# Output staging rebuilt: per-duo stores from a two-slot result row in the DLRM tower kernel

A Trainium2 kernel in raw Bass, reviewed for correctness before it was run.

## The reference

~~~python
import numpy as np
import jax
import jax.numpy as jnp
def _softmax(x, axis=-1):
    return jax.nn.softmax(x, axis=axis)
def _gelu(x):
    return jax.nn.gelu(x, approximate=True)
def _silu(x):
    return jax.nn.silu(x)
def _sigmoid(x):
    return jax.nn.sigmoid(x)
def _layernorm(x, axis=-1, eps=1e-05):
    m = jnp.mean(x, axis=axis, keepdims=True)
    v = jnp.var(x, axis=axis, keepdims=True)
    return (x - m) / jnp.sqrt(v + eps)
def _scatter_add(tgt, idx, src, axis=0):
    return tgt.at[idx].add(src)
def _segment_sum(src, seg, n):
    return jax.ops.segment_sum(src, seg, n)
kernel_name = 'mk_dlrm_tower_d1_rec_r8_432acd'
def setup_inputs(seed: int=0):
    np.random.seed(seed)
    _w = jnp.asarray
    def _rec_inputs():
        import jax
        import jax.numpy as jnp
        _tk = jax.random.key(seed)
        ids = jnp.stack([jax.random.randint(jax.random.fold_in(_tk, 200 + f), (2048,), 0, v, jnp.int32) for f, v in enumerate([12500, 1250, 12500, 1000, 125000, 12500, 1250, 1250, 1250, 1000, 12500, 1250, 1000, 1250, 1000, 1250, 12500, 12500, 1000, 1250, 1000, 1250, 1000, 1250, 1000, 1250])], axis=1)
        tbl_0 = 0.05 * jax.random.normal(jax.random.fold_in(_tk, 500 + 0), (12500, 128), jnp.float32)
        tbl_1 = 0.05 * jax.random.normal(jax.random.fold_in(_tk, 500 + 1), (1250, 128), jnp.float32)
        tbl_2 = 0.05 * jax.random.normal(jax.random.fold_in(_tk, 500 + 2), (12500, 128), jnp.float32)
        tbl_3 = 0.05 * jax.random.normal(jax.random.fold_in(_tk, 500 + 3), (1000, 128), jnp.float32)
        tbl_4 = 0.05 * jax.random.normal(jax.random.fold_in(_tk, 500 + 4), (125000, 128), jnp.float32)
        tbl_5 = 0.05 * jax.random.normal(jax.random.fold_in(_tk, 500 + 5), (12500, 128), jnp.float32)
        tbl_6 = 0.05 * jax.random.normal(jax.random.fold_in(_tk, 500 + 6), (1250, 128), jnp.float32)
        tbl_7 = 0.05 * jax.random.normal(jax.random.fold_in(_tk, 500 + 7), (1250, 128), jnp.float32)
        tbl_8 = 0.05 * jax.random.normal(jax.random.fold_in(_tk, 500 + 8), (1250, 128), jnp.float32)
        tbl_9 = 0.05 * jax.random.normal(jax.random.fold_in(_tk, 500 + 9), (1000, 128), jnp.float32)
        tbl_10 = 0.05 * jax.random.normal(jax.random.fold_in(_tk, 500 + 10), (12500, 128), jnp.float32)
        tbl_11 = 0.05 * jax.random.normal(jax.random.fold_in(_tk, 500 + 11), (1250, 128), jnp.float32)
        tbl_12 = 0.05 * jax.random.normal(jax.random.fold_in(_tk, 500 + 12), (1000, 128), jnp.float32)
        tbl_13 = 0.05 * jax.random.normal(jax.random.fold_in(_tk, 500 + 13), (1250, 128), jnp.float32)
        tbl_14 = 0.05 * jax.random.normal(jax.random.fold_in(_tk, 500 + 14), (1000, 128), jnp.float32)
        tbl_15 = 0.05 * jax.random.normal(jax.random.fold_in(_tk, 500 + 15), (1250, 128), jnp.float32)
        tbl_16 = 0.05 * jax.random.normal(jax.random.fold_in(_tk, 500 + 16), (12500, 128), jnp.float32)
        tbl_17 = 0.05 * jax.random.normal(jax.random.fold_in(_tk, 500 + 17), (12500, 128), jnp.float32)
        tbl_18 = 0.05 * jax.random.normal(jax.random.fold_in(_tk, 500 + 18), (1000, 128), jnp.float32)
        tbl_19 = 0.05 * jax.random.normal(jax.random.fold_in(_tk, 500 + 19), (1250, 128), jnp.float32)
        tbl_20 = 0.05 * jax.random.normal(jax.random.fold_in(_tk, 500 + 20), (1000, 128), jnp.float32)
        tbl_21 = 0.05 * jax.random.normal(jax.random.fold_in(_tk, 500 + 21), (1250, 128), jnp.float32)
        tbl_22 = 0.05 * jax.random.normal(jax.random.fold_in(_tk, 500 + 22), (1000, 128), jnp.float32)
        tbl_23 = 0.05 * jax.random.normal(jax.random.fold_in(_tk, 500 + 23), (1250, 128), jnp.float32)
        tbl_24 = 0.05 * jax.random.normal(jax.random.fold_in(_tk, 500 + 24), (1000, 128), jnp.float32)
        tbl_25 = 0.05 * jax.random.normal(jax.random.fold_in(_tk, 500 + 25), (1250, 128), jnp.float32)
        _rk = jax.random.fold_in(_tk, 7)
        r_dense_output = -0.000520686 + 1.00062 * jax.random.normal(jax.random.fold_in(_rk, 101), (2048, 128), jnp.float32)
        W_top1 = 0.0405887 * jax.random.normal(jax.random.fold_in(_tk, 801), (607, 512), jnp.float32)
        W_top2 = 0.0441942 * jax.random.normal(jax.random.fold_in(_tk, 802), (512, 256), jnp.float32)
        W_top3 = 0.0625 * jax.random.normal(jax.random.fold_in(_tk, 803), (256, 1), jnp.float32)
        b_top1 = jnp.zeros((512,), jnp.float32)
        b_top2 = jnp.zeros((256,), jnp.float32)
        return (r_dense_output, ids, tbl_0, tbl_1, tbl_2, tbl_3, tbl_4, tbl_5, tbl_6, tbl_7, tbl_8, tbl_9, tbl_10, tbl_11, tbl_12, tbl_13, tbl_14, tbl_15, tbl_16, tbl_17, tbl_18, tbl_19, tbl_20, tbl_21, tbl_22, tbl_23, tbl_24, tbl_25, W_top1, b_top1, W_top2, b_top2, W_top3)
    r_dense_output, ids, tbl_0, tbl_1, tbl_2, tbl_3, tbl_4, tbl_5, tbl_6, tbl_7, tbl_8, tbl_9, tbl_10, tbl_11, tbl_12, tbl_13, tbl_14, tbl_15, tbl_16, tbl_17, tbl_18, tbl_19, tbl_20, tbl_21, tbl_22, tbl_23, tbl_24, tbl_25, W_top1, b_top1, W_top2, b_top2, W_top3 = _rec_inputs()
    def _L0_rec_setup():
        import jax, jax.numpy as jnp
        import numpy as np
        B, NUM_SPARSE, D = (2048, 26, 128)
        key = jax.random.key(seed)
        k1, k2 = jax.random.split(key)
        dense_output = jax.random.normal(k1, (B, D), dtype=jnp.float32)
        embeddings = jax.random.normal(k2, (B, NUM_SPARSE, D), dtype=jnp.float32)
        return {'dense_output': dense_output, 'embeddings': embeddings}
    _L0_rec_all = _L0_rec_setup()
    _L0_rec_in = {k: v for k, v in _L0_rec_all.items() if k in ()}
    del _L0_rec_all
    return {'r_dense_output': r_dense_output, 'ids': ids, 'tbl_0': tbl_0, 'tbl_1': tbl_1, 'tbl_2': tbl_2, 'tbl_3': tbl_3, 'tbl_4': tbl_4, 'tbl_5': tbl_5, 'tbl_6': tbl_6, 'tbl_7': tbl_7, 'tbl_8': tbl_8, 'tbl_9': tbl_9, 'tbl_10': tbl_10, 'tbl_11': tbl_11, 'tbl_12': tbl_12, 'tbl_13': tbl_13, 'tbl_14': tbl_14, 'tbl_15': tbl_15, 'tbl_16': tbl_16, 'tbl_17': tbl_17, 'tbl_18': tbl_18, 'tbl_19': tbl_19, 'tbl_20': tbl_20, 'tbl_21': tbl_21, 'tbl_22': tbl_22, 'tbl_23': tbl_23, 'tbl_24': tbl_24, 'tbl_25': tbl_25, 'W_top1': W_top1, 'b_top1': b_top1, 'W_top2': W_top2, 'b_top2': b_top2, 'W_top3': W_top3}
def reference(r_dense_output, ids, tbl_0, tbl_1, tbl_2, tbl_3, tbl_4, tbl_5, tbl_6, tbl_7, tbl_8, tbl_9, tbl_10, tbl_11, tbl_12, tbl_13, tbl_14, tbl_15, tbl_16, tbl_17, tbl_18, tbl_19, tbl_20, tbl_21, tbl_22, tbl_23, tbl_24, tbl_25, W_top1, b_top1, W_top2, b_top2, W_top3):
    import jax
    import jax.numpy as jnp
    def _L0_rec_ref(dense_output, embeddings):
        import jax, jax.numpy as jnp
        import numpy as np
        B, NUM_SPARSE, D = (2048, 26, 128)
        combined = jnp.concatenate([dense_output[:, None, :], embeddings], axis=1)
        interactions = jnp.einsum('bfd,bgd->bfg', combined, combined)
        F = combined.shape[1]
        iu, ju = jnp.triu_indices(F, k=1)
        interactions_flat = interactions[:, iu, ju]
        return jnp.concatenate([dense_output, interactions_flat], axis=1)
    e = jnp.stack([tbl_0[ids[:, 0]], tbl_1[ids[:, 1]], tbl_2[ids[:, 2]], tbl_3[ids[:, 3]], tbl_4[ids[:, 4]], tbl_5[ids[:, 5]], tbl_6[ids[:, 6]], tbl_7[ids[:, 7]], tbl_8[ids[:, 8]], tbl_9[ids[:, 9]], tbl_10[ids[:, 10]], tbl_11[ids[:, 11]], tbl_12[ids[:, 12]], tbl_13[ids[:, 13]], tbl_14[ids[:, 14]], tbl_15[ids[:, 15]], tbl_16[ids[:, 16]], tbl_17[ids[:, 17]], tbl_18[ids[:, 18]], tbl_19[ids[:, 19]], tbl_20[ids[:, 20]], tbl_21[ids[:, 21]], tbl_22[ids[:, 22]], tbl_23[ids[:, 23]], tbl_24[ids[:, 24]], tbl_25[ids[:, 25]]], axis=1)
    z = _L0_rec_ref(r_dense_output, e)
    z = z.reshape(z.shape[0], -1)
    h = jnp.concatenate([z, r_dense_output], axis=1)
    h = jnp.maximum(h @ W_top1 + b_top1, 0.0)
    h = jnp.maximum(h @ W_top2 + b_top2, 0.0)
    y = h @ W_top3
    return y
_drawn_inputs = setup_inputs
def setup_inputs(seed=0):
    import zlib
    import numpy as np
    out = dict(_drawn_inputs(seed))
    spreads = {'b_top1': (0.0, 0.1), 'b_top2': (0.0, 0.1)}
    factors = {}
    for name, (base, spread) in spreads.items():
        noise = np.random.default_rng([zlib.crc32(name.encode()), seed]).standard_normal(out[name].shape)
        drawn = base * np.exp(spread * noise) if base else spread * noise
        out[name] = jnp.asarray(drawn.astype(out[name].dtype))
    for name, factor in factors.items():
        out[name] = (out[name] * factor).astype(out[name].dtype)
    return out
~~~

## The kernel before

This version passed the check below.

~~~python
import concourse.bass as bass
from concourse import mybir
from contextlib import ExitStack
P = 128
D = 128
GROUP = 4
DUO = 2 * P
HOT_TABLES = ((1000, 8), (1250, 1))
ROWS_P = 125
def dlrm_program(nc, dense_pairs, dense_rows, gather_idx, hot_idx, gathered, small, W1_dense, W1_pairs,
                 b1, W2, b2, w3, out):
    f32, f32r, i32 = mybir.dt.float32, mybir.dt.float32r, mybir.dt.int32
    ALU = mybir.AluOpType
    ACT = mybir.ActivationFunctionType
    batch = out.shape[0]
    DUOS = batch // DUO
    NG, NS = len(gathered), len(small)
    F = 1 + NG + NS
    PAIR = 2
    M = PAIR * (F - 1)
    LANE = P // 2
    MT = LANE + M
    H1, H2 = W1_dense.shape[-1], W2.shape[-1]
    M1, M2 = H1 // P, H2 // P
    PARTS = M1 + M2 + 1
    TILES = 2 * DUOS
    T_GROUPS = TILES * NG // 4
    SLOTS = 5
    G_SIZE = 8
    G_FILLS = DUO // GROUP // G_SIZE
    TILE_J = P // GROUP
    DUO_J = DUO // GROUP
    TILE_FILLS = TILE_J // G_SIZE
    ET_RING = 3
    RING = 4
    ID_RING = 3
    SPREAD_P = ROWS_P // 16 * 16
    BANKS = 5
    TABLE_K = [table.shape[0] // ROWS_P for table in small]
    TABLE_BASE = [sum(TABLE_K[:t]) for t in range(NS)]
    K_KINDS = sorted(set(TABLE_K))
    ROW_BASE = {k: sum(x for x in K_KINDS if x < k) for k in K_KINDS}
    CHUNK_K = 4
    CHUNK_LIST = []
    for t, k in enumerate(TABLE_K):
        pieces = -(-k // CHUNK_K)
        ends = [k * (i + 1) // pieces for i in range(pieces)]
        CHUNK_LIST += [(t, start, end - start) for start, end in zip([0] + ends, ends)]
    CHUNKS = len(CHUNK_LIST)
    HOT_FILLS = -(-NS // 2)
    HEAD_IDS = {1: 1, 3: 2, 5: 3, 7: 4}
    FILL_FIRST = [min(c for c in range(CHUNKS) if CHUNK_LIST[c][0] // 2 == i) for i in range(HOT_FILLS)]
    FILL_LAST = [max(c for c in range(CHUNKS) if CHUNK_LIST[c][0] // 2 == i) for i in range(HOT_FILLS)]
    FIRST = -(-2 * NG // 4) * 4
    KP = 3
    PAIRS = KP * P
    COLUMNS = [range(c, min(c + 4, F)) for c in range(1, F, 4)]
    BLOCKS = [range(1, 3), range(3, 5)] + COLUMNS[1:]
    CUTS, block_base, rows_so_far = [], {}, 0
    for block in BLOCKS:
        n, first, left = len(block), 0, block[-1]
        block_base[block] = rows_so_far
        while left:
            kp, row = divmod(rows_so_far, P)
            many = min(left, (P - row) // n)
            CUTS.append((first, many, block, kp, row))
            first, left, rows_so_far = first + many, left - many, rows_so_far + many * n
    assert rows_so_far == PAIRS
    KP_CUTS = [sum(cut[3] == kp for cut in CUTS) for kp in range(KP)]
    TURNED = DUOS - 2
    def moves(d):
        return [("Z", d, i) for i in range(len(CUTS))] if d < TURNED else []
    def columns(d):
        return [("C", d, b) for b in range(len(COLUMNS))]
    def splits(d):
        return [("split", d, kp) for kp in range(KP)]
    def parts(d):
        return [("part", d, p) for p in range(PARTS)]
    HALVES = range(2 * DUOS + 1)
    WEIGHT = {"gram": 3, "hot": 2, "C": 1, "Z": 0, "split": 1, "part": 4}
    def spread(steps, among):
        total, passed, placed, mixed = sum(WEIGHT[x[0]] for x in among), 0, 0, []
        for x in among:
            mixed.append(x)
            passed += WEIGHT[x[0]]
            while placed < len(steps) and (placed + 1) * total <= passed * (len(steps) + 1):
                mixed.append(steps[placed])
                placed += 1
        return mixed + steps[placed:]
    def turns_of(h):
        return [("T", n) for n in range(T_GROUPS) if 4 * n // NG == h]
    def steps_of(h):
        d, late = divmod(h, 2)
        grams = [("gram", (h - 1) // 2, (h - 1) % 2 * TILE_FILLS + i) for i in range(TILE_FILLS)] if h else []
        if h == TILES:
            rest = parts(DUOS - 2)[M1:]
            return (rest[:1] + grams[:2] + rest[1:2] + grams[2:] + rest[2:] + columns(DUOS - 1) +
                    splits(DUOS - 1) + parts(DUOS - 1))
        turns = turns_of(h)
        hots = [("hot", d + late, c) for c in range(CHUNKS)] if d + late < DUOS else []
        if h == 0:
            return hots[:5] + spread(turns, hots[5:])
        hots = hots[:CHUNKS // 2] if late else hots[CHUNKS // 2:]
        steps = []
        for i in range(TILE_FILLS):
            steps += grams[i:i + 1] + hots[i:i + 1]
        left = hots[TILE_FILLS:]
        if h == TILES - 1:
            after = parts(d - 2)[M1:] + columns(d - 1) + splits(d - 1) + parts(d - 1)[:M1]
        elif late:
            after = spread(left, parts(d - 2)[M1:]) if d >= 2 else left
        elif d >= 2:
            after = splits(d - 2) + moves(d - 1) + left[:1] + spread(left[1:], parts(d - 2)[:M1])
        else:
            after = moves(d - 1) + left
        return spread(turns, steps + after)
    STEPS = [step for h in HALVES for step in steps_of(h)]
    def hot_fill(d, c):
        return ("hot", d, FILL_FIRST[CHUNK_LIST[c][0] // 2])
    def place_fills():
        ends = {hot_fill(*step[1:]) if step[0] == "hot" else step: i for i, step in enumerate(STEPS)}
        ended, used, filled, places = [-1] * BANKS, [0] * BANKS, [0] * BANKS, {}
        for i, step in enumerate(STEPS):
            if step[0] in ("gram", "Z") or (step[0] == "hot" and step[2] not in FILL_FIRST):
                continue
            if step[0] == "split" and step[1] < TURNED:
                continue
            bank = min(range(BANKS), key=lambda x: ended[x])
            assert ended[bank] < i
            filled[bank] += step[0] != "hot"
            places[step] = (bank, used[bank], filled[bank])
            used[bank] += 1
            ended[bank] = ends[step]
        return places
    PLACE = place_fills()
    def feature_and_tile(n, i):
        return (4 * n + i) % NG, (4 * n + i) // NG
    def gram_number(d, i):
        return d * G_FILLS + i
    def chunk_number(d, c):
        return d * CHUNKS + c
    ctx = ExitStack()
    with ctx:
        def sb(name, shape, dt):
            return ctx.enter_context(nc.sbuf_tensor(name, shape, dt))
        def pb(name, shape, dt):
            return ctx.enter_context(nc.psum_tensor(name, shape, dt))
        def sem(name):
            return ctx.enter_context(nc.semaphore(name))
        def sems(name, n):
            return [sem(f"{name}{i}") for i in range(n)]
        E = sb("E", [P, SLOTS, 4, D], f32)
        ET = sb("ET", [P, ET_RING, TILE_J, 2, F, PAIR], f32)
        tab_hi = sb("tab_hi", [P, sum(TABLE_K), D], f32r)
        tab_lo = sb("tab_lo", [P, sum(TABLE_K), D], f32r)
        one_hot = sb("one_hot", [P, RING, CHUNK_K, DUO], f32r)
        gidx = sb("gidx", [P, TILES * NG], i32)
        oidx = sb("oidx", [P, ID_RING, 2, DUO], i32)
        row_int = sb("row_int", [P, sum(K_KINDS)], i32)
        ident = sb("ident", [P, P], f32)
        second = sb("second", [P, 1], f32)
        S = sb("S", [P, F - 1, 2, DUO_J], f32)
        ZH = sb("ZH", [P, KP * H1 + 2 * H1], f32)
        Z = ZH[:, 0:KP * DUO].rearrange("p (k v j) -> p k v j", k=KP, v=GROUP)
        h1 = ZH[:, KP * DUO:(KP + M1) * DUO].rearrange("p (m n) -> p m n", m=M1)
        Zp = sb("Zp", [P, 2, KP, DUO], f32r)
        Zp_hi, Zp_lo = Zp[:, 0], Zp[:, 1]
        w1p_hi, w1p_lo = sb("w1p_hi", [P, KP, H1], f32r), sb("w1p_lo", [P, KP, H1], f32r)
        Zd = sb("Zd", [P, DUO], f32)
        dense = sb("dense", [P, 2, DUO], f32)
        w1d = sb("w1d", [P, H1], f32)
        h2 = sb("h2", [P, M2, DUO], f32)
        w2 = sb("w2", [P, M1, H2], f32)
        w3s = sb("w3s", [P, M2], f32)
        b1s, b2s = sb("b1s", [P, M1], f32), sb("b2s", [P, M2], f32)
        Y = sb("Y", [1, batch - DUO], f32)
        Y_last = oidx[0:1, 0, 0, :].bitcast(f32)
        psB = [pb(f"psB{i}", [P, 512], f32) for i in range(BANKS)]
        psR = pb("psR", [P, 512], f32)
        psG = [pb(f"psG{i}", [P, 512], f32) for i in range(2)]
        U = ET[:, (TILES - 3) % ET_RING].rearrange("p j h f s -> p (j h f s)")[:, 0:GROUP * PAIRS].rearrange(
            "p (v r) -> p v r", v=GROUP)
        raw_ET = ET[:, ET_RING - 1].rearrange("p j h f s -> p (j h f s)")
        raw_S, raw_w2 = S[:, :, :, :].rearrange("p f a j -> p (f a j)"), w2[:, :, :].rearrange("p k n -> p (k n)")
        raw_places = [(raw_ET, 0), (raw_ET, 1), (raw_ET, 2), (ZH, 0), (ZH, 1),
                      (raw_S, 0), (raw_S, 1), (raw_w2, 0), (raw_S[:, 2 * TABLE_K[0] * D:], 0)]
        def raw_table(h):
            tile, i = raw_places[h]
            return tile[0:ROWS_P, i * TABLE_K[h] * D:(i + 1) * TABLE_K[h] * D]
        def table_rows(tab, h):
            return tab[0:ROWS_P, TABLE_BASE[h]:TABLE_BASE[h] + TABLE_K[h]].rearrange("p k d -> p (k d)")
        raw_w1p = ZH[:, 0:KP * H1].rearrange("p (k n) -> p k n", k=KP)
        raw_w1d = ZH[:, KP * H1:].rearrange("p (a n) -> p a n", a=2)
        gidx_in = sems("gidx_in", 2)
        dense_in = sems("dense_in", 2)
        Zd_in = sem("Zd_in")
        oidx_in = sems("oidx_in", ID_RING)
        dense_out = sem("dense_out")
        table_in = sems("table_in", NS)
        w1d_in, w1p_in, weights_in = sem("w1d_in"), sem("w1p_in"), sem("weights_in")
        gathered_in = sems("gathered_in", SLOTS)
        Y_out = sem("Y_out")
        zeroed, ident_ready, row_id_ready = sem("zeroed"), sem("ident_ready"), sem("row_id_ready")
        row_int_ready, second_ready = sem("row_int_ready"), sem("second_ready")
        hi_ready, lo_ready = sem("hi_ready"), sem("lo_ready")
        w1d_ready, w1_hi_ready, w1_lo_ready = sem("w1d_ready"), sem("w1_hi_ready"), sem("w1_lo_ready")
        Z_in = sems("Z_in", KP)
        Zp_hi_ready, Zp_lo_ready = sem("Zp_hi_ready"), sem("Zp_lo_ready")
        bank_full, bank_out = sems("bank_full", BANKS), sems("bank_out", BANKS)
        G_full, G_first, G_out = sems("G_full", 2), sems("G_first", 2), sems("G_out", 2)
        G_cleared = sem("G_cleared")
        hot_full, hot_used = sems("hot_full", RING), sems("hot_used", RING)
        def wait_count(eng, sem_, count):
            if count > 0:
                eng.wait_ge(sem_, count)
        def wait_full(eng, fill):
            bank, _, filled = PLACE[fill]
            eng.wait_ge(bank_full[bank], filled)
            return psB[bank], bank_out[bank]
        def wait_empty(eng, fill):
            bank, used, _ = PLACE[fill]
            wait_count(eng, bank_out[bank], used)
            return psB[bank], bank_full[bank]
        def wait_out(eng, fill):
            bank, used, _ = PLACE[fill]
            eng.wait_ge(bank_out[bank], used + 1)
        def load_oidx(queue, n):
            d, first = n // HOT_FILLS, n % HOT_FILLS * 2
            many = min(2, NS - first)
            queue.dma_start(oidx[:, n % ID_RING, 0:many].rearrange("p t n -> p (t n)"),
                            hot_idx[d, first * DUO:(first + many) * DUO].partition_broadcast(P)
                            ).then_inc(oidx_in[n % ID_RING], 16)
        def load_next_oidx(queue, n):
            if n >= ID_RING:
                d, fill = divmod(n - ID_RING, HOT_FILLS)
                m = chunk_number(d, FILL_LAST[fill])
                queue.wait_ge(hot_full[m % RING], m // RING + 1)
            load_oidx(queue, n)
        def pairs_moved(d, i, v):
            first, many, block, kp, row = CUTS[i]
            at = v // PAIR * LANE + v % PAIR + PAIR * first
            return (Z[row:row + many * len(block), kp, v],
                    S[at:at + PAIR * many:PAIR, block[0] - 1:block[-1], d % 2, :])
        block = ctx.enter_context(nc.Block())
        @block.gpsimd
        def _(pool):
            for k in K_KINDS:
                nc.gpsimd.iota(row_int[:, ROW_BASE[k]:ROW_BASE[k] + k], pattern=[[1, k]], base=0,
                               channel_multiplier=k).then_inc(row_int_ready, 1)
            nc.gpsimd.memset(ident[:, :], 0.0).then_inc(zeroed, 1)
            pool.wait_ge(zeroed, 1)
            nc.gpsimd.affine_select(out=ident[:, :], in_=ident[:, :], compare_op=ALU.not_equal,
                                    fill=1.0, base=0, pattern=[[-1, P]],
                                    channel_multiplier=1).then_inc(ident_ready, 1)
            pool.wait_ge(ident_ready, 1)
            pool.wait_ge(gidx_in[0], 16)
            for n in range(T_GROUPS):
                if n == FIRST // 4:
                    pool.wait_ge(gidx_in[1], 16)
                if n >= SLOTS:
                    wait_full(pool, ("T", n - SLOTS))
                for i in range(4):
                    nc.gpsimd.indirect_dma_start(
                        E[:, n % SLOTS, i, :], None, gathered[feature_and_tile(n, i)[0]],
                        bass.IndirectOffsetOnAxis(ap=gidx[:, 4 * n + i:4 * n + i + 1], axis=0),
                    ).then_inc(gathered_in[n % SLOTS], 16)
        @block.sync
        def _(sp):
            def move_pairs(d, i):
                if i == 0:
                    for g in (gram_number(d, G_FILLS - 2), gram_number(d, G_FILLS - 1)):
                        sp.wait_ge(G_out[g % 2], g // 2 + 1)
                    sp.wait_ge(w1_lo_ready, 1)
                    wait_count(sp, Zp_lo_ready, KP * d)
                for v in range(GROUP):
                    to, pairs = pairs_moved(d, i, v)
                    sp.dma_start(to, pairs).then_inc(Z_in[CUTS[i][3]], 16)
            def load_dense(d):
                sp.dma_start(dense[:, d % 2], dense_pairs[d]).then_inc(dense_in[d % 2], 16)
            def load_table(h):
                rows = small[h].rearrange("(p k) d -> p (k d)", k=TABLE_K[h])
                for part in (slice(0, SPREAD_P), slice(SPREAD_P, ROWS_P)):
                    sp.dma_start(raw_table(h)[part], rows[part]).then_inc(table_in[h], 16)
            sp.dma_start(gidx[:, 0:FIRST], gather_idx[:, 0:FIRST]).then_inc(gidx_in[0], 16)
            load_oidx(sp, 0)
            for h in range(NS):
                load_table(h)
                if h == 2:
                    load_dense(0)
                if h in HEAD_IDS:
                    load_next_oidx(sp, HEAD_IDS[h])
            sp.dma_start(gidx[:, FIRST:], gather_idx[:, FIRST:]).then_inc(gidx_in[1], 16)
            load_dense(1)
            def load_weights():
                sp.wait_ge(lo_ready, NS)
                sp.dma_start(raw_w1d, W1_dense.rearrange("a p n -> p a n")).then_inc(w1d_in, 16)
                sp.dma_start(raw_w1p, W1_pairs.rearrange("(k p) n -> p k n", k=KP)).then_inc(w1p_in, 16)
                sp.dma_start(w2[:, :, :], W2.rearrange("(k p) n -> p k n", p=P)).then_inc(weights_in, 16)
                sp.dma_start(b1s[:, :], b1).then_inc(weights_in, 16)
                sp.dma_start(b2s[:, :], b2).then_inc(weights_in, 16)
                sp.dma_start(w3s[:, :], w3).then_inc(weights_in, 16)
                sp.dma_start(Zd[:, :], dense_rows[0]).then_inc(Zd_in, 16)
            for h in HALVES:
                for step in steps_of(h):
                    if step == ("hot", 0, FILL_LAST[HOT_FILLS + 1 - ID_RING]):
                        load_weights()
                    elif step[0] == "gram" and step[2] == G_FILLS - 1 and step[1] + 2 < DUOS:
                        sp.wait_ge(dense_out, step[1] + 1)
                        load_dense(step[1] + 2)
                    elif step[0] == "Z":
                        move_pairs(step[1], step[2])
            rows = out.rearrange("(a n) o -> a (n o)", a=1)
            last = batch - DUO
            wait_out(sp, ("part", DUOS - 2, PARTS - 1))
            sp.dma_start(rows[:, 0:last], Y[:, :]).then_inc(Y_out, 16)
            wait_out(sp, ("part", DUOS - 1, PARTS - 1))
            sp.dma_start(rows[:, last:], Y_last).then_inc(Y_out, 16)
            sp.wait_ge(Y_out, 16 * 2)
        @block.tensor
        def _(pe):
            def turn_gathered(n):
                pe.wait_ge(gathered_in[n % SLOTS], 64 * (n // SLOTS + 1))
                bank, full = wait_empty(pe, ("T", n))
                for i in range(4):
                    turned = nc.tensor.transpose(bank[:, i * P:(i + 1) * P],
                                                 E[:, n % SLOTS, i, :], ident[:, :])
                turned.then_inc(full, 1)
            def hot_chunk(d, c):
                m, bank = chunk_number(d, c), psB[PLACE[hot_fill(d, c)][0]]
                t, k0, many = CHUNK_LIST[c]
                if c in FILL_FIRST:
                    wait_empty(pe, hot_fill(d, c))
                if d == 0 and k0 == 0:
                    pe.wait_ge(hi_ready, t + 1)
                pe.wait_ge(hot_full[m % RING], m // RING + 1)
                for tab in (tab_hi, tab_lo):
                    if d == 0 and k0 == 0 and tab is tab_lo:
                        pe.wait_ge(lo_ready, t + 1)
                    for i in range(many):
                        product = nc.tensor.matmul(
                            bank[:, t % 2 * DUO:(t % 2 + 1) * DUO], tab[0:ROWS_P, TABLE_BASE[t] + k0 + i, :],
                            one_hot[0:ROWS_P, m % RING, i, :],
                            start=(k0 + i == 0 and tab is tab_hi),
                            stop=(k0 + i == TABLE_K[t] - 1 and tab is tab_lo))
                product.then_inc(hot_used[m % RING], 1)
            def wait_ET(tile):
                last = {}
                for fill in ([("T", n) for n in range(tile * NG // 4, ((tile + 1) * NG - 1) // 4 + 1)] +
                             [("hot", tile // 2, c) for c in FILL_FIRST]):
                    bank, used, _ = PLACE[fill]
                    last[bank] = max(last.get(bank, 0), used + 1)
                for bank, count in last.items():
                    pe.wait_ge(bank_out[bank], count)
                pe.wait_ge(dense_out, tile // 2 + 1)
            def gram_fill(d, i):
                g, tile = gram_number(d, i), 2 * d + i // TILE_FILLS
                if i % TILE_FILLS == 0:
                    wait_ET(tile)
                wait_count(pe, G_out[g % 2], g // 2)
                for a in range(G_SIZE):
                    j = i % TILE_FILLS * G_SIZE + a
                    for q in range(GROUP // PAIR):
                        two = ET[:, tile % ET_RING, j, q].rearrange("p f s -> p (f s)")
                        gram = nc.tensor.matmul(psG[g % 2][q * LANE:q * LANE + M, a * M:(a + 1) * M],
                                                two[:, 0:M], two[:, PAIR:], start=True, stop=True)
                gram.then_inc(G_full[g % 2], 1)
            def turn_columns(d, b):
                if b == 0:
                    for g in (gram_number(d, G_FILLS - 2), gram_number(d, G_FILLS - 1)):
                        pe.wait_ge(G_out[g % 2], g // 2 + 1)
                bank, full = wait_empty(pe, ("C", d, b))
                for i, c in enumerate(COLUMNS[b]):
                    turned = nc.tensor.transpose(bank[0:DUO_J, i * P:i * P + MT], S[0:MT, c - 1, d % 2, :],
                                                 ident[0:MT, 0:MT])
                turned.then_inc(full, 1)
            def turn_pairs(d, kp):
                if kp == 0:
                    last = {}
                    for b in range(len(COLUMNS)):
                        bank, used, _ = PLACE["C", d, b]
                        last[bank] = used + 1
                    for bank, count in last.items():
                        pe.wait_ge(bank_out[bank], count)
                bank, full = wait_empty(pe, ("split", d, kp))
                for v in range(GROUP):
                    turned = nc.tensor.transpose(bank[:, v * DUO_J:(v + 1) * DUO_J],
                                                 U[0:DUO_J, v, kp * P:(kp + 1) * P], ident[0:DUO_J, 0:DUO_J])
                turned.then_inc(full, 1)
            def perceptron_part(d, p):
                bank, full = wait_empty(pe, ("part", d, p))
                def written(other):
                    wait_out(pe, ("part", d, other))
                if p < M1:
                    cols = slice(p * P, (p + 1) * P)
                    if p == 0:
                        pe.wait_ge(Zd_in, 16 * (d + 1))
                    nc.tensor.matmul(bank[:, 0:DUO], w1d[:, cols], Zd[:, :], start=True, stop=False)
                    for kp in range(KP):
                        if p == 0:
                            if d < TURNED:
                                pe.wait_ge(Zp_lo_ready, KP * d + kp + 1)
                            else:
                                wait_out(pe, ("split", d, kp))
                        for w, z in ((w1p_hi, Zp_hi), (w1p_hi, Zp_lo), (w1p_lo, Zp_hi)):
                            layer = nc.tensor.matmul(bank[:, 0:DUO], w[:, kp, cols], z[:, kp, :],
                                                     start=False, stop=(kp == KP - 1 and w is w1p_lo))
                elif p < M1 + M2:
                    cols = slice((p - M1) * P, (p - M1 + 1) * P)
                    for q in range(M1):
                        if p == M1:
                            written(q)
                        layer = nc.tensor.matmul(bank[:, 0:DUO], w2[:, q, cols], h1[:, q, :],
                                                 start=(q == 0), stop=(q == M1 - 1))
                else:
                    for q in range(M2):
                        written(M1 + q)
                        layer = nc.tensor.matmul(bank[0:1, 0:DUO], w3s[:, q:q + 1], h2[:, q, :],
                                                 start=(q == 0), stop=(q == M2 - 1))
                layer.then_inc(full, 1)
            pe.wait_ge(ident_ready, 1)
            for h in HALVES:
                if h == 1:
                    pe.wait_ge(G_cleared, 2)
                if h == 4:
                    pe.wait_ge(weights_in, 16 * 4)
                    pe.wait_ge(w1d_ready, 1)
                    pe.wait_ge(w1_lo_ready, 1)
                for step in steps_of(h):
                    if step[0] == "T":
                        turn_gathered(step[1])
                    elif step[0] == "hot":
                        hot_chunk(step[1], step[2])
                    elif step[0] == "gram":
                        gram_fill(step[1], step[2])
                    elif step[0] == "C":
                        turn_columns(*step[1:])
                    elif step[0] == "split" and step[1] >= TURNED:
                        turn_pairs(*step[1:])
                    elif step[0] == "part":
                        perceptron_part(*step[1:])
        def gram_samples(g, q):
            return psG[g % 2][0:MT, 0:G_SIZE * M].rearrange("p (a f s) -> p f a s", a=G_SIZE, s=PAIR)[:, :, :, q]
        def gram_rows(d, i):
            return S[0:MT, :, d % 2, i * G_SIZE:(i + 1) * G_SIZE]
        def on_scalar(b):
            return b % 2 == 0
        def empty_columns(eng, d, b):
            bank, emptied = wait_full(eng, ("C", d, b))
            for block in BLOCKS:
                if block[0] not in COLUMNS[b]:
                    continue
                n, high, base = len(block), block[-1], block_base[block]
                at = block[0] - COLUMNS[b][0]
                turned = bank[0:DUO_J, at * P:(at + n) * P].rearrange(
                    "p (c h f s) -> p h s f c", c=n, h=2, s=PAIR)[:, :, :, 0:high]
                rows = U[0:DUO_J, :, base:base + n * high].rearrange("p (h s) (f c) -> p h s f c", h=2, c=n)
                copied = nc.scalar.copy(rows, turned) if eng is nc.scalar else nc.vector.tensor_copy(rows, turned)
            copied.then_inc(emptied, 1)
        def pairs_as_rows(d, kp):
            return Z[:, kp].rearrange("p v j -> p (v j)") if d < TURNED else psB[PLACE["split", d, kp][0]][:, 0:DUO]
        def empty_part(eng, d, p):
            bank, emptied = wait_full(eng, ("part", d, p))
            if p == PARTS - 1:
                done = nc.scalar.copy(Y[:, d * DUO:(d + 1) * DUO] if d < DUOS - 1 else Y_last, bank[0:1, 0:DUO])
            else:
                bias = b1s[:, p:p + 1] if p < M1 else b2s[:, p - M1:p - M1 + 1]
                dst = h1[:, p, :] if p < M1 else h2[:, p - M1, :]
                if eng is nc.scalar:
                    done = nc.scalar.activation(dst, bank[:, 0:DUO], ACT.Relu, bias=bias)
                else:
                    done = nc.vector.tensor_scalar(dst, bank[:, 0:DUO], bias, 0.0, ALU.add, ALU.max)
            done.then_inc(emptied, 1)
        @block.scalar
        def _(act):
            def round_table(h):
                act.wait_ge(table_in[h], 32)
                nc.scalar.copy(table_rows(tab_hi, h), raw_table(h)).then_inc(hi_ready, 1)
            def round_W1():
                act.wait_ge(w1p_in, 16)
                nc.scalar.copy(w1p_hi[:, :, :], raw_w1p).then_inc(w1_hi_ready, 1)
            def features(tile, f, n):
                return ET[:, tile % ET_RING].rearrange("p j h f s -> p f j h s")[:, f:f + n]
            def empty_gathered(n):
                bank, emptied = wait_full(act, ("T", n))
                if 4 * n % (2 * NG) < 4:
                    place_dense(4 * n // (2 * NG))
                for tile in sorted({feature_and_tile(n, i)[1] for i in range(4)}):
                    places = [i for i in range(4) if feature_and_tile(n, i)[1] == tile]
                    i, many = places[0], len(places)
                    copied = nc.scalar.copy(
                        features(tile, 1 + feature_and_tile(n, i)[0], many),
                        bank[:, i * P:(i + many) * P].rearrange(
                            "p (f j h s) -> p f j h s", f=many, h=2, s=PAIR))
                copied.then_inc(emptied, 1)
            def place_dense(d):
                act.wait_ge(dense_in[d % 2], 16 * (d // 2 + 1))
                for half in range(2):
                    placed = nc.scalar.copy(ET[:, (2 * d + half) % ET_RING, :, :, 0],
                                            dense[:, d % 2, half * P:(half + 1) * P].rearrange(
                                                "p (j h s) -> p j h s", h=2, s=PAIR))
                placed.then_inc(dense_out, 1)
            def empty_hot(d, c):
                m, bank = chunk_number(d, c), PLACE[hot_fill(d, c)][0]
                act.wait_ge(hot_used[m % RING], m // RING + 1)
                first = CHUNK_LIST[c][0] // 2 * 2
                many = min(2, NS - first)
                for half in range(2):
                    copied = nc.scalar.copy(
                        features(2 * d + half, 1 + NG + first, many),
                        psB[bank][:, 0:many * DUO].rearrange(
                            "p (f t j h s) -> p t f j h s", f=many, t=2, h=2, s=PAIR)[:, half])
                copied.then_inc(bank_out[bank], 1)
            def empty_gram_first(d, i):
                g = gram_number(d, i)
                act.wait_ge(G_full[g % 2], g // 2 + 1)
                nc.scalar.copy(gram_rows(d, i), gram_samples(g, 0)).then_inc(G_first[g % 2], 1)
            def round_pairs(d, kp):
                if d < TURNED:
                    act.wait_ge(Z_in[kp], 16 * GROUP * KP_CUTS[kp] * (d + 1))
                else:
                    wait_full(act, ("split", d, kp))
                if kp == 0 and d:
                    wait_full(act, ("part", d - 1, M1 - 1))
                nc.scalar.copy(Zp_hi[:, kp, :], pairs_as_rows(d, kp)).then_inc(Zp_hi_ready, 1)
            def load_Zd(d):
                wait_full(act, ("part", d - 1, M1 - 1))
                act.dma_start(Zd[:, :], dense_rows[d]).then_inc(Zd_in, 16)
            for h in range(2):
                round_table(h)
            rounded_tables = 2
            for h in HALVES:
                if h == 1:
                    act.wait_ge(lo_ready, NS)
                if h == 2:
                    round_W1()
                    act.wait_ge(w1d_ready, 1)
                if h == 4:
                    act.wait_ge(weights_in, 16 * 4)
                    act.wait_ge(w1_lo_ready, 1)
                for step in steps_of(h):
                    if step[0] == "T":
                        empty_gathered(step[1])
                    elif step[0] == "hot":
                        if step[1] == 0 and step[2] % 2 == 0 and rounded_tables < NS:
                            round_table(rounded_tables)
                            rounded_tables += 1
                        if step[2] in FILL_LAST:
                            empty_hot(step[1], step[2])
                            n = step[1] * HOT_FILLS + FILL_LAST.index(step[2]) + ID_RING
                            if max(HEAD_IDS.values()) < n < DUOS * HOT_FILLS:
                                load_next_oidx(act, n)
                    elif step[0] == "gram":
                        empty_gram_first(step[1], step[2])
                    elif step[0] == "C" and on_scalar(step[2]):
                        empty_columns(nc.scalar, *step[1:])
                    elif step[0] == "split":
                        round_pairs(*step[1:])
                    elif step[0] == "part" and step[2] % 2 == 0:
                        empty_part(nc.scalar, *step[1:])
                        if step[2] == M1 and step[1] + 1 < DUOS:
                            load_Zd(step[1] + 1)
        @block.vector
        def _(dve):
            def build_one_hot(m):
                d, c = m // CHUNKS, m % CHUNKS
                t, k0, many = CHUNK_LIST[c]
                n = d * HOT_FILLS + t // 2
                if c in FILL_FIRST:
                    dve.wait_ge(oidx_in[n % ID_RING], 16 * (n // ID_RING + 1))
                wait_count(dve, hot_used[m % RING], m // RING)
                row = ROW_BASE[TABLE_K[t]] + k0
                ids = oidx[0:ROWS_P, n % ID_RING, t % 2, :].unsqueeze(1).to_broadcast([ROWS_P, many, DUO])
                rows = psR[0:ROWS_P, row:row + many].unsqueeze(2).to_broadcast([ROWS_P, many, DUO])
                nc.vector.tensor_tensor(one_hot[0:ROWS_P, m % RING, 0:many], ids, rows,
                                        ALU.is_equal).then_inc(hot_full[m % RING], 1)
            def split_table(h):
                dve.wait_ge(hi_ready, h + 1)
                nc.vector.tensor_tensor(table_rows(tab_lo, h), raw_table(h), table_rows(tab_hi, h).bitcast(f32),
                                        ALU.subtract).then_inc(lo_ready, 1)
            def split_W1():
                dve.wait_ge(w1d_in, 16)
                nc.vector.tensor_tensor(w1d[:, :], raw_w1d[:, 0, :], raw_w1d[:, 1, :],
                                        ALU.add).then_inc(w1d_ready, 1)
                dve.wait_ge(w1_hi_ready, 1)
                nc.vector.tensor_tensor(w1p_lo[:, :, :], raw_w1p, w1p_hi[:, :, :].bitcast(f32),
                                        ALU.subtract).then_inc(w1_lo_ready, 1)
            def empty_gram(d, i):
                g = gram_number(d, i)
                dve.wait_ge(G_first[g % 2], g // 2 + 1)
                mine = second[0:MT, :].bitcast(i32).unsqueeze(2).to_broadcast([MT, F - 1, G_SIZE])
                nc.vector.copy_predicated(gram_rows(d, i), mine, gram_samples(g, 1)).then_inc(G_out[g % 2], 1)
            def split_pairs(d, kp):
                dve.wait_ge(Zp_hi_ready, KP * d + kp + 1)
                split = nc.vector.tensor_tensor(Zp_lo[:, kp, :], pairs_as_rows(d, kp),
                                                Zp_hi[:, kp, :].bitcast(f32), ALU.subtract)
                split.then_inc(Zp_lo_ready if d < TURNED else bank_out[PLACE["split", d, kp][0]], 1)
            for psum in psG:
                nc.vector.memset(psum[:, :], 0.0).then_inc(G_cleared, 1)
            dve.wait_ge(ident_ready, 1)
            nc.vector.tensor_reduce(second[:, :], ident[:, :].rearrange("p (x s) -> p x s", s=PAIR)[:, :, 1],
                                    mybir.AxisListType.X, ALU.add).then_inc(second_ready, 1)
            dve.wait_ge(second_ready, 1)
            dve.wait_ge(row_int_ready, len(K_KINDS))
            nc.vector.tensor_copy(psR[:, 0:sum(K_KINDS)], row_int[:, :]).then_inc(row_id_ready, 1)
            dve.wait_ge(row_id_ready, 1)
            for m in range(RING):
                build_one_hot(m)
                if m % 2:
                    split_table(m // 2)
            built_tables = 2
            for h in HALVES:
                if h == 2:
                    split_W1()
                for step in steps_of(h):
                    if step[0] == "hot":
                        m = chunk_number(step[1], step[2]) + RING
                        if m < DUOS * CHUNKS:
                            build_one_hot(m)
                        if step[1] == 0 and step[2] % 2 == 0 and built_tables < NS:
                            split_table(built_tables)
                            built_tables += 1
                    elif step[0] == "gram":
                        empty_gram(step[1], step[2])
                    elif step[0] == "C" and not on_scalar(step[2]):
                        empty_columns(nc.vector, *step[1:])
                    elif step[0] == "split":
                        split_pairs(*step[1:])
                    elif step[0] == "part" and step[2] % 2 == 1:
                        empty_part(nc.vector, *step[1:])
_TABLES = 26
def kernel(**inputs):
    import numpy as _np
    import concourse.bacc as _bacc
    from concourse import mybir as _mybir
    from concourse.bass_utils import run_bass_kernel_spmd as _run
    x = {name: _np.asarray(a) for name, a in inputs.items()}
    batch = x["ids"].shape[0]
    small = [t for rows, many in HOT_TABLES
             for t in [t for t in range(_TABLES) if x[f"tbl_{t}"].shape[0] == rows][:many]]
    gathered = [t for t in range(_TABLES) if t not in small]
    duos = batch // DUO
    ids = x["ids"].reshape(duos, GROUP, 2, 32, _TABLES).transpose(0, 2, 3, 1, 4)
    ids = ids.reshape(duos, 2, P, _TABLES)
    gather_idx = ids[:, :, :, gathered].transpose(2, 0, 1, 3).reshape(P, duos * len(gathered) * 2)
    hot_idx = ids[:, :, :, small].reshape(duos, DUO, len(small)).transpose(0, 2, 1)
    dense = x["r_dense_output"].reshape(duos, DUO, D)
    dense_rows = dense.transpose(0, 2, 1)
    dense_pairs = dense.reshape(duos, GROUP, DUO // GROUP, D).transpose(0, 3, 2, 1).reshape(duos, D, DUO)
    order = [0] + [1 + t for t in gathered + small]
    F = len(order)
    first = _np.cumsum([0] + [F - 1 - a for a in range(F)])
    W1 = x["W_top1"]
    blocks = [(1, 3), (3, 5)] + [(c, min(c + 4, F)) for c in range(5, F, 4)]
    rows = []
    for low, high in blocks:
        for f in range(high - 1):
            for c in range(low, high):
                a, b = sorted((order[f], order[c]))
                rows.append(W1[128 + int(first[a]) + b - a - 1] if f < c else _np.zeros_like(W1[0]))
    arrays = {
        "dense_pairs": dense_pairs,
        "dense_rows": dense_rows,
        "gather_idx": gather_idx,
        "hot_idx": hot_idx.reshape(duos, len(small) * DUO),
        "W1_dense": _np.stack([W1[:128], W1[-128:]]),
        "W1_pairs": _np.stack(rows),
        "b1": x["b_top1"].reshape(-1, 128).T,
        "W2": x["W_top2"],
        "b2": x["b_top2"].reshape(-1, 128).T,
        "w3": x["W_top3"].reshape(-1, 128).T,
    }
    for t in range(_TABLES):
        arrays[f"tbl_{t}"] = x[f"tbl_{t}"]
    arrays = {name: _np.ascontiguousarray(a) for name, a in arrays.items()}
    nc = _bacc.Bacc("TRN2", target_bir_lowering=False, num_devices=1)
    aps = {name: nc.dram_tensor(name, a.shape, _mybir.dt.from_np(a.dtype), kind="ExternalInput").ap()
           for name, a in arrays.items()}
    out = nc.dram_tensor("out", (batch, 1), _mybir.dt.float32, kind="ExternalOutput").ap()
    dlrm_program(nc, aps["dense_pairs"], aps["dense_rows"], aps["gather_idx"], aps["hot_idx"],
                 [aps[f"tbl_{t}"] for t in gathered], [aps[f"tbl_{t}"] for t in small],
                 aps["W1_dense"], aps["W1_pairs"], aps["b1"], aps["W2"], aps["b2"], aps["w3"], out)
    result = _run(nc, [arrays], core_ids=[0])
    return result.results[0]["out"]
~~~

## The change

The change shrinks the on-chip result row from nearly the whole batch to two slots of 256 values and removes the last duo's borrowed space in `oidx`. Each duo's results are stored as soon as its last perceptron part is copied out, so the stores overlap later work instead of waiting for the end. The scalar engine waits on the store semaphore before it writes a slot again, and the sync engine waits for all eight stores at the end.

~~~diff
--- before.py
+++ after.py
@@ -172,10 +172,9 @@
         h2 = sb("h2", [P, M2, DUO], f32)
         w2 = sb("w2", [P, M1, H2], f32)
         w3s = sb("w3s", [P, M2], f32)
         b1s, b2s = sb("b1s", [P, M1], f32), sb("b2s", [P, M2], f32)
-        Y = sb("Y", [1, batch - DUO], f32)
-        Y_last = oidx[0:1, 0, 0, :].bitcast(f32)
+        Y = sb("Y", [1, 2, DUO], f32)
         psB = [pb(f"psB{i}", [P, 512], f32) for i in range(BANKS)]
         psR = pb("psR", [P, 512], f32)
         psG = [pb(f"psG{i}", [P, 512], f32) for i in range(2)]
         U = ET[:, (TILES - 3) % ET_RING].rearrange("p j h f s -> p (j h f s)")[:, 0:GROUP * PAIRS].rearrange(
@@ -280,8 +279,12 @@
             def load_table(h):
                 rows = small[h].rearrange("(p k) d -> p (k d)", k=TABLE_K[h])
                 for part in (slice(0, SPREAD_P), slice(SPREAD_P, ROWS_P)):
                     sp.dma_start(raw_table(h)[part], rows[part]).then_inc(table_in[h], 16)
+            def store_rows(d):
+                wait_out(sp, ("part", d, PARTS - 1))
+                sp.dma_start(out[d * DUO:(d + 1) * DUO].rearrange("(a n) o -> a (n o)", a=1),
+                             Y[:, d % 2]).then_inc(Y_out, 16)
             sp.dma_start(gidx[:, 0:FIRST], gather_idx[:, 0:FIRST]).then_inc(gidx_in[0], 16)
             load_oidx(sp, 0)
             for h in range(NS):
                 load_table(h)
@@ -306,17 +309,13 @@
                         load_weights()
                     elif step[0] == "gram" and step[2] == G_FILLS - 1 and step[1] + 2 < DUOS:
                         sp.wait_ge(dense_out, step[1] + 1)
                         load_dense(step[1] + 2)
+                    elif step[0] == "part" and step[2] == PARTS - 1:
+                        store_rows(step[1])
                     elif step[0] == "Z":
                         move_pairs(step[1], step[2])
-            rows = out.rearrange("(a n) o -> a (n o)", a=1)
-            last = batch - DUO
-            wait_out(sp, ("part", DUOS - 2, PARTS - 1))
-            sp.dma_start(rows[:, 0:last], Y[:, :]).then_inc(Y_out, 16)
-            wait_out(sp, ("part", DUOS - 1, PARTS - 1))
-            sp.dma_start(rows[:, last:], Y_last).then_inc(Y_out, 16)
-            sp.wait_ge(Y_out, 16 * 2)
+            sp.wait_ge(Y_out, 16 * DUOS)
         @block.tensor
         def _(pe):
             def turn_gathered(n):
                 pe.wait_ge(gathered_in[n % SLOTS], 64 * (n // SLOTS + 1))
@@ -460,9 +459,11 @@
             return Z[:, kp].rearrange("p v j -> p (v j)") if d < TURNED else psB[PLACE["split", d, kp][0]][:, 0:DUO]
         def empty_part(eng, d, p):
             bank, emptied = wait_full(eng, ("part", d, p))
             if p == PARTS - 1:
-                done = nc.scalar.copy(Y[:, d * DUO:(d + 1) * DUO] if d < DUOS - 1 else Y_last, bank[0:1, 0:DUO])
+                if d >= 2:
+                    eng.wait_ge(Y_out, 16 * (d - 1))
+                done = nc.scalar.copy(Y[:, d % 2], bank[0:1, 0:DUO])
             else:
                 bias = b1s[:, p:p + 1] if p < M1 else b2s[:, p - M1:p - M1 + 1]
                 dst = h1[:, p, :] if p < M1 else h2[:, p - M1, :]
                 if eng is nc.scalar:
~~~

## The check

The check is the build for the chip, then a run in the instruction-level simulator with its race detector on. The run must end, and the outputs must be finite and agree with the reference within bounds. The ways it can end:

A. it passes
B. a data race: two accesses to the same memory (SBUF, PSUM or DRAM) that nothing orders, a PSUM bank conflict among them
C. a semaphore race: a wait that different increments can meet, or an increment or clear that is not ordered with a wait and can change what the wait sees
D. deadlock or hang: instructions wait on each other for ever, whether the build finds the cycle, the simulator stops, or the run times out
E. NaN or inf turns up in an output or on the way
F. wrong values: finite, but they differ from the reference by more than the check allows
G. a read of memory that was never written or still holds another tile's data, or an access out of bounds
H. the build refuses the kernel: no space, an operand or instruction that the hardware rules do not allow, or a check of the builder such as low-precision accumulation
I. the chip stops the program with an error

## The review, before the run

With batch 2048 and `DUO` 256, `DUOS` is 8. `PARTS` is 4 + 2 + 1 = 7, so the output part is p = 6, which is even and always runs on the scalar engine.

**Y slots and `Y_out` (greatest risk).** The scalar engine writes `Y[:, d % 2]`, and the sync queue's DMA reads it.
- Write before read is ordered by `wait_out(sp, ("part", d, PARTS - 1))`. The `bank_out` increment sits on the copy itself, and each bank is refilled only after the previous emptying, so `used + 1` names one increment.
- Read before the next write rests on `eng.wait_ge(Y_out, 16 * (d - 1))`. For duo d this is meant to say that stores 0 to d-2 have landed.

All eight stores increment the one semaphore `Y_out`, so the question is whether store d-1 can be in flight while store d-2 is unfinished. Take d = 2, where the wait is for 16:
- The scalar engine writes slot 0 for duo 0, and sync issues store 0.
- It writes slot 1 for duo 1 with no `Y_out` wait, since `if d >= 2` is false. Sync then issues store 1.
- Between the two stores, sync waits only on `G_out`, `dense_out`, `w1_lo_ready`, `Zp_lo_ready` and the part's `bank_out`. None of these depends on store 0 having completed.
- The scalar engine then waits for 16 while stores 0 and 1 may together contribute up to 32.

The same holds for every later d. The part copy for d-1 waited only for stores up to d-3, so neither store d-2 nor store d-1 has been waited for on `Y_out` at the wait for 16·(d-1).

The Trainium skill's page "DMA: Bandwidth & Descriptors" says a DMA's 16 counts come from up to 16 engines that finish independently. It also says two in-flight DMAs sharing a semaphore can satisfy the earlier threshold together, and that one queue does not order completion. The wait therefore does not prove that slot d % 2 has been read.

In practice a duo probably lasts much longer than a 1 KiB store, so the values would come out right. A race detector that works by ordering will still see store 1's increment unordered with the wait for 16.

The rest of the kernel avoids this pattern. `gidx_in` and `dense_in` are pairs, `oidx_in` is a ring, and `table_in` has one semaphore per table. `weights_in` is waited on only at its full 64. The old `Y_out` was waited on only at its full 32.

**Final wait.** `sp.wait_ge(Y_out, 16 * DUOS)` asks for 128, and eight stores give 128. As a full count it is sound.

**Step coverage.** The odd halves 5 to 13 hold parts 4 to 6 of duos 0 to 4, half 15 holds duo 5's, and half 16 holds duos 6 and 7. Each (d, 6) appears once, so there are eight stores.

**Deadlock.** Sync now blocks inside the step loop, but it follows the same step order as the scalar engine. Store d waits on a copy at the same step, whose inputs come from earlier steps. The scalar wait at d needs store d-2, issued many steps earlier. `load_dense` and `move_pairs` are delayed but never needed before their own step. No cycle found.

**Shapes and bounds.** `out[d * DUO:(d + 1) * DUO]` rearranged with a=1 is [1, 256], and `Y[:, d % 2]` is [1, 256] f32. DRAM ranges are disjoint. Y falls from 1792 to 512 floats, so space is easier.

**Uninitialised reads.** Each store follows a full write of its slot.

**`oidx`.** Dropping `Y_last` removes an alias and adds none.

**Numerics and PSUM.** Matmuls, bank placement and weights are unchanged.

The place that deserves the least trust is the `Y_out` wait in `empty_part`. A semaphore per slot, with a wait for that slot's own count, would close it.

Chances: A 9%, B 6%, C 80%, D 2%, E 0.5%, F 1%, G 0.5%, H 0.5%, I 0.5%.

Forecast: C.

## The result

The version failed with a semaphore race.

~~~text
SemaphoreRace: Activation (I-5289) waits for semaphore $126 Y_out >= 16, which can be met by SP (I-1072) (incremented it to 16) and also by SP (I-1120) (incremented it to 32): on hardware the wait may pass after either.
~~~

## The repair

A later version passed the same check. Against the failing version:

~~~diff
--- before.py
+++ after.py
@@ -173,7 +173,7 @@
         w2 = sb("w2", [P, M1, H2], f32)
         w3s = sb("w3s", [P, M2], f32)
         b1s, b2s = sb("b1s", [P, M1], f32), sb("b2s", [P, M2], f32)
-        Y = sb("Y", [1, 2, DUO], f32)
+        Y = sb("Y", [1, DUO], f32)
         psB = [pb(f"psB{i}", [P, 512], f32) for i in range(BANKS)]
         psR = pb("psR", [P, 512], f32)
         psG = [pb(f"psG{i}", [P, 512], f32) for i in range(2)]
@@ -283,7 +283,7 @@
             def store_rows(d):
                 wait_out(sp, ("part", d, PARTS - 1))
                 sp.dma_start(out[d * DUO:(d + 1) * DUO].rearrange("(a n) o -> a (n o)", a=1),
-                             Y[:, d % 2]).then_inc(Y_out, 16)
+                             Y[:, :]).then_inc(Y_out, 16)
             sp.dma_start(gidx[:, 0:FIRST], gather_idx[:, 0:FIRST]).then_inc(gidx_in[0], 16)
             load_oidx(sp, 0)
             for h in range(NS):
@@ -460,9 +460,9 @@
         def empty_part(eng, d, p):
             bank, emptied = wait_full(eng, ("part", d, p))
             if p == PARTS - 1:
-                if d >= 2:
-                    eng.wait_ge(Y_out, 16 * (d - 1))
-                done = nc.scalar.copy(Y[:, d % 2], bank[0:1, 0:DUO])
+                if d:
+                    eng.wait_ge(Y_out, 16 * d)
+                done = nc.scalar.copy(Y[:, :], bank[0:1, 0:DUO])
             else:
                 bias = b1s[:, p:p + 1] if p < M1 else b2s[:, p - M1:p - M1 + 1]
                 dst = h1[:, p, :] if p < M1 else h2[:, p - M1, :]
~~~

## Which parts matter

Each of these was run through the same check:

- only the part of the repair at lines 176 to 176 (from `Y = sb("Y", [1, 2, DUO], f32)`) of the failing version: was refused by the build ("AssertionError: in_.size() = 1, out.size() = 256 in_.shape = (1,), out.shape = (1, 256) /   line 680, in kernel: dlrm_program(nc, aps["dense_pairs"], aps["dense_rows"], aps["gather_idx"], aps["hot_idx"], /   line 266, in dlrm_program: @block.sync")
- only the part of the repair at lines 286 to 286 (from `Y[:, d % 2]).then_inc(Y_out, 16)`) of the failing version: was refused by the build ("AssertionError: in_.size() = 512, out.size() = 256 in_.shape = (1, 2, 256), out.shape = (1, 256) /   line 680, in kernel: dlrm_program(nc, aps["dense_pairs"], aps["dense_rows"], aps["gather_idx"], aps["hot_idx"], /   line 266, in dlrm_program: @block.sync")
- only the part of the repair at lines 463 to 465 (from `if d >= 2:`) of the failing version: was refused by the build ("AssertionError: tensor_copy free size mismatch: AP[0] has 512 elements per partition, AP[1] has 256 elements per partition /   line 680, in kernel: dlrm_program(nc, aps["dense_pairs"], aps["dense_rows"], aps["gather_idx"], aps["hot_idx"], /   line 474, in dlrm_program: @block.scalar")
- the repair without its part at lines 176 to 176 (from `Y = sb("Y", [1, 2, DUO], f32)`) of the failing version: was refused by the build ("AssertionError: in_.size() = 512, out.size() = 256 in_.shape = (1, 2, 256), out.shape = (1, 256) /   line 680, in kernel: dlrm_program(nc, aps["dense_pairs"], aps["dense_rows"], aps["gather_idx"], aps["hot_idx"], /   line 266, in dlrm_program: @block.sync")
- the repair without its part at lines 286 to 286 (from `Y[:, d % 2]).then_inc(Y_out, 16)`) of the failing version: was refused by the build ("AssertionError: in_.size() = 1, out.size() = 256 in_.shape = (1,), out.shape = (1, 256) /   line 680, in kernel: dlrm_program(nc, aps["dense_pairs"], aps["dense_rows"], aps["gather_idx"], aps["hot_idx"], /   line 266, in dlrm_program: @block.sync")
- the repair without its part at lines 463 to 465 (from `if d >= 2:`) of the failing version: was refused by the build ("AssertionError: tensor_copy free size mismatch: AP[0] has 1 elements per partition, AP[1] has 256 elements per partition /   line 680, in kernel: dlrm_program(nc, aps["dense_pairs"], aps["dense_rows"], aps["gather_idx"], aps["hot_idx"], /   line 474, in dlrm_program: @block.scalar")

## Why

**The fault.** All eight stores add to one semaphore, while the scalar engine waits for intermediate counts of it. Each store is issued in `store_rows(d)` with `Y[:, d % 2]).then_inc(Y_out, 16)`. Before reusing a slot, `empty_part` does `if d >= 2:` and then `eng.wait_ge(Y_out, 16 * (d - 1))`. That wait is meant to say that store d-2, which reads slot d % 2, has finished.

**How the message arises.** `16 * (d - 1)` equals 16 only for d = 2, so the reported Activation wait guards the output copy of duo 2. `Y_out` is incremented nowhere but in `store_rows`, which sync runs in duo order. The increment to 16 therefore belongs to store 0 and the one to 32 to store 1.

1. The scalar engine copies duo 0 into slot 0 and sync issues store 0.
2. The scalar engine copies duo 1 into slot 1. No `Y_out` wait guards this copy, because `d >= 2` is false.
3. Sync sees that copy through `wait_out(sp, ("part", d, PARTS - 1))` and issues store 1. Nothing on the way makes sync wait for store 0 to complete.
4. The scalar engine reaches the wait for 16 with neither store's `Y_out` increment waited for. Either increment can be the one that lets it pass, which is what the tool reports.

The arithmetic repeats for d = 3 to 7. The copy of duo d-1 asked only for 16·(d-2), meant as stores up to d-3, so neither store d-2's nor store d-1's increment has been waited for at the wait for 16·(d-1). The report names only the first case.

**What removes it.** The repair waits `16 * d` for every d above 0, so it asks for every store issued so far. Store d cannot be issued before copy d, and copy d follows this wait, so at most 16·d can ever have been added when the wait is pending. Copy d-1 already waited for 16·(d-1), so store d-1 is the only store outstanding and the only one that can raise the count to 16·d. This is a cure: the wait now proves the earlier stores have completed. The price is that a copy can no longer start while the previous store is in flight. No cost was measured.

**The other lines.** `Y = sb("Y", [1, DUO], f32)` and the two `Y[:, :]` accesses drop the second slot. By the argument above they do not order anything; a second slot simply has no use once each copy waits for all stores before it. With one slot the stronger wait is also necessary, since the old wait would leave store d-1 free to read the row while copy d writes it.

**What the runs of parts show.** All six were refused by the build for size mismatches, because the tile's shape and its two accesses must change together. They show that coupling and nothing about the semaphore.

**Not settled.** Keeping `Y[:, d % 2]` and two slots while changing only the wait to `16 * d` should also pass; not run. Two semaphores indexed by d % 2, with a wait of 16·(d // 2) before the copy and a final wait of 64 on each, should keep the overlap; not run. `sp.wait_ge(Y_out, 16 * DUOS)` asks for 128, the full total of eight stores. It is the same in the passing version.

## On a chip

It could do harm: the Trainium skill's page "DMA: Bandwidth & Descriptors" says that two transfers in flight on one semaphore can fill an earlier threshold together, so duo 6's copy could overwrite slot 0 while store 4 still reads it, and wrong rows would reach `out`. That needs a 1 KiB store to be still unfinished two duos later, which looks unlikely from the code; no chip run is shown.

## The review in hindsight

The review named the fault and chose the right letter. The deciding step was to ask how much could have been added by the time of the wait, not only whether enough would be: "The scalar engine then waits for 16 while stores 0 and 1 may together contribute up to 32."

It backed this by listing what sync waits on between the two stores and finding nothing tied to store 0's completion. The tool named the same threshold and the same two increments.

It also separated the intermediate waits from `sp.wait_ge(Y_out, 16 * DUOS)`, which it judged sound, and that line stayed in the passing version. Its proposed cure, a semaphore per slot, differs from the repair and was not run; it should keep the overlap that the repair gives up.

## What to carry to other kernels

When a buffer goes from being stored once to being a ring of slots, look again at its completion semaphore: a wait for the full total of all its increments cannot be met early, but a wait at an intermediate count can be. For each such wait, count the largest value the semaphore could reach before the wait passes; if a transfer beyond the threshold can be issued before then, without its issuer having waited for the transfers counted, the wait does not say which transfer finished. Two ways out are to wait for everything that can have been issued by then, as the passing version does, or to follow the skill's rule of one semaphore per in-flight slot, and make the same count again for each semaphore.
